# A change to a kernel

A Trainium2 kernel in raw Bass. Each change is traced through the code before it is run; then its result is given, and at the end why.

## The inputs

The reference program's inputs, by name, type and shape:

~~~text
x: float32 [8, 64, 256]
ctx_1024: float32 [8, 1024, 256]
mask_BxSxS2_ik1: int32 [8, 64, 1024]
L0_xattn_w_q: float32 [256, 256]
L0_xattn_w_k: float32 [256, 256]
L0_xattn_w_v: float32 [256, 256]
L0_xattn_w_o: float32 [256, 256]
L0_xattn_b_q: float32 [256]
L0_xattn_b_k: float32 [256]
L0_xattn_b_v: float32 [256]
L0_xattn_b_o: float32 [256]
L0_attn_log_dt: float32 [256, 1]
L0_attn_inv_w_real: float32 [256, 16]
L0_attn_w_imaginary: float32 [256, 16]
L0_attn_B: float32 [256, 16, 2]
L0_attn_P: float32 [1, 256, 16, 2]
L0_attn_C: float32 [256, 16, 2]
L0_attn_D: float32 [256]
L0_ffn_keys: float32 [16, 256]
L0_ffn_w1: float32 [16, 1024, 256]
L0_ffn_b1: float32 [16, 1024]
L0_ffn_w2: float32 [16, 256, 1024]
L0_ffn_b2: float32 [16, 256]
L0_ffn_rw: float32 [16, 256]
L0_ffn_rb: float32 [16]
L1_xattn_gamma: float32 [256]
L1_xattn_beta: float32 [256]
L1_attn_W_in: float32 [1024, 256]
L1_attn_W_out: float32 [256, 512]
L1_attn_W_sB: float32 [16, 512]
L1_attn_W_sC: float32 [16, 512]
L1_attn_W_sD1: float32 [128, 512]
L1_attn_W_sD2: float32 [512, 128]
L1_attn_conv_w: float32 [512, 1, 4]
L1_attn_conv_b: float32 [512]
L1_attn_A_param: float32 [512, 16]
L1_attn_D_param: float32 [512]
L1_ffn_gate_w: float32 [8, 256]
L1_ffn_wg: float32 [8, 128, 256]
L1_ffn_wu: float32 [8, 128, 256]
L1_ffn_wd: float32 [8, 256, 128]
L1_ffn_sg: float32 [128, 256]
L1_ffn_su: float32 [128, 256]
L1_ffn_sd: float32 [256, 128]
~~~

## The kernel

This version passes the check below. Parts that the changes do not touch are left out, as marked.

~~~python
from contextlib import ExitStack
import concourse.bass as bass
import numpy as np
from concourse import mybir
F32 = mybir.dt.float32
F32R = mybir.dt.float32r
I32 = mybir.dt.int32
ACT = mybir.ActivationFunctionType
ALU = mybir.AluOpType
AX = mybir.AxisListType
P = 128
B, S, D = 8, 64, 256
KEYS = 1024
# ... lines 14 to 17 left out
HEADS, DH = 16, 16
HPC = HEADS // DC
PAIRS, PAIR_W = HPC // 2, 2 * DH
EPS = 1e-5
NSTATE, MODES = 16, 5
# ... lines 23 to 31 left out
UNITS = FC
GS = 2
# ... lines 34 to 37 left out
KEYS_AT, VALUES_AT, NEXT_KEYS_AT = (0, 2), (1, 3, 4, 6), (5, 7)
G_BANKS, EARLY_B, EARLY_C = (3, 4, 5, 0), 4, 3
X_BANKS, X1_BANKS = (6, 7), (4, 5)
STACKS = D // 64
STAGE_AT, PHASE_AT, PLAN_END = 51 * 1024, 83 * 1024, 207 * 1024
def columns(widths):
    at, out = 0, {}
# ... lines 45 to 48 left out
FIRST, FIRST_W = columns([("wq", DC * 2 * D), ("bq", STACKS), ("wk", DC * D), ("bk", DC), ("wv", DC * D)])
TABLE, TABLE_W = columns([
    ("ident", P), ("quad", 4), ("pick", PAIR_W), ("before0", E0 * E0),
    ("before1", ROUTED1 * ROUTED1), ("ar", MODES), ("ai", MODES), ("cr", MODES), ("ci", MODES),
    ("alpha", B * MODES), ("beta", B * MODES), ("ones", P), ("minus_half", TC), ("minus_one", DC * MODES)])
LATER, LATER_W = columns([
# ... lines 55 to 59 left out
ROWS, ROWS_W = columns([("bv", D), ("bo", D), ("gamma", D), ("beta", D), ("rb", E0)])
# ... lines 61 to 65 left out
        self.eng, self.sem, self.count = eng, sem, 0
# ... lines 67 to 79 left out
def build(nc, d, out):
    ctx = ExitStack()
    with ctx:
        names = set()
        def sem(name):
            assert name not in names
            names.add(name)
            return ctx.enter_context(nc.semaphore(name))
# ... lines 88 to 99 left out
        rows = sb("common", "rows", [P, ROWS_W])
        b2 = sb("common", "b2", [E0, D])
        X = sb("common", "X", [P, TC, D])
# ... lines 103 to 124 left out
        k_stack = sb("phase", "k_stack", [P, STACKS, KEYS], F32R)
        V = sb("phase", "V", [P, KC, D])
        probs = [sb("phase", f"probs{k}", [P, KEYS]) for k in range(2)]
        probsT = [sb("phase", f"probsT{k}", [P, KC, PAIRS, P]) for k in range(DC)]
        q_part = [sb("phase", f"q_{n}", [P, STACKS, TOK], F32R) for n in ("hi", "lo")]
        q_stack = [sb("phase", f"q_stack_{n}", [P, STACKS, 4, S], F32R) for n in ("hi", "lo")]
        negmax_raw = [sb("phase", f"negmax_raw{k}", [P, 1]) for k in range(2)]
        negmax = [sb("phase", f"negmax{k}", [P, 1]) for k in range(2)]
        sums = [sb("phase", f"sums{k}", [P, PAIRS]) for k in range(DC)]
        inv_sums = [sb("phase", f"inv_sums{k}", [P, PAIRS]) for k in range(DC)]
        inv_diag = sb("phase", "inv_diag", [P, PAIRS, P])
# ... lines 136 to 196 left out
        f_lo = [sb("phase", f"f_lo{k}", [P, 3 * D], F32R) for k in range(FB)]
        x1_hi = sb("phase", "x1_hi", [P, DC, TOK], F32R)
        x1_lo = sb("phase", "x1_lo", [P, DC, TOK], F32R)
        act_f = [sb("phase", f"act_f{k}", [P, TOK]) for k in range(FB)]
        hid_f = [sb("phase", f"hid_f{k}", [P, TOK]) for k in range(FB)]
        hid_hi = [sb("phase", f"hid_hi{k}", [P, TOK], F32R) for k in range(FB)]
        hid_lo = [sb("phase", f"hid_lo{k}", [P, TOK], F32R) for k in range(FB)]
        logits1 = sb("phase", "logits1", [P, TC, ROUTED1])
        above1 = sb("phase", "above1", [P, TC, ROUTED1, ROUTED1])
        tied1 = sb("phase", "tied1", [P, TC, ROUTED1, ROUTED1])
        rank1 = sb("phase", "rank1", [P, TC, ROUTED1])
        best1 = sb("phase", "best1", [P, TC])
        gate1 = sb("phase", "gate1", [P, TC, E1])
        banks = ctx.enter_context(nc.psum_tensor("banks", [P, 8, 512], F32))
        def pb(i):
            return banks[:, i, :] if isinstance(i, int) else banks[:, bass.ds(i, 1), :].rearrange("p a n -> p (a n)")
        def two(i):
            return banks[:, 2 * i:2 * i + 2, :].rearrange("p a n -> p (a n)")
        loaded = {n: sem("loaded_" + n) for n in ("x", "first", "table", "later", "rows", "b2")}
        ctx_loaded = sem("ctx_loaded")
        raw_loaded = [sem(f"raw_loaded{k}") for k in range(2)]
        stored = sem("stored")
        dve_step, pool_step, act_step = sem("dve_step"), sem("pool_step"), sem("act_step")
        stats_ready, moments_ready, var_ready, rstd_ready, xn_ready = (
            sem(n) for n in ("stats_ready", "moments_ready", "var_ready", "rstd_ready", "xn_ready"))
        pair_var_ready, pair_rstd_ready = sem("pair_var_ready"), sem("pair_rstd_ready")
        xt_done, xt0_ready, xt1_ready = sem("xt_done"), sem("xt0_ready"), sem("xt1_ready")
        q_done, q_hi_ready, q_lo_ready, heads_ready = sem("q_done"), sem("q_hi_ready"), sem("q_lo_ready"), sem("heads_ready")
        w_hi_ready, w_lo_ready, ctx_hi_ready, ctx_lo_ready = (
            sem(n) for n in ("w_hi_ready", "w_lo_ready", "ctx_hi_ready", "ctx_lo_ready"))
        proj_done, k_hi_ready, piece_taken = sem("proj_done"), sem("k_hi_ready"), sem("piece_taken")
        scores_done, raw_max, max_ready, exp_done = sem("scores_done"), sem("raw_max"), sem("max_ready"), sem("exp_done")
        t_done, pt0_ready, pt1_ready = sem("t_done"), sem("pt0_ready"), sem("pt1_ready")
        quarter_done, masked_ready, attn_ready = sem("quarter_done"), sem("masked_ready"), sem("attn_ready")
        inverted, diag_ready, spread_taken, tile_added = (
            sem(n) for n in ("inverted", "diag_ready", "spread_taken", "tile_added"))
        out_done, x_updated = sem("out_done"), sem("x_updated")
        s4_norm = sem("s4_norm")
        s4_exp, taps_ready = sem("s4_exp"), sem("taps_ready")
        conv_ready, silu_ready, back_done = sem("conv_ready"), sem("silu_ready"), sem("back_done")
        hi_done, lo_done, x_hi_ready, x_lo_ready = sem("hi_done"), sem("lo_done"), sem("x_hi_ready"), sem("x_lo_ready")
        keys_ready, logits_done, ssq_ready = sem("keys_ready"), sem("logits_done"), sem("ssq_ready")
        centred, gate_exp, gate_ready = sem("centred"), sem("gate_exp"), sem("gate_ready")
        gate_turned, gateT_ready, bias_done, bias_added = (sem(n) for n in ("gate_turned", "gateT_ready", "bias_done", "bias_added"))
        up_done, gelu_done, h_hi_ready, h_ready = sem("up_done"), sem("gelu_done"), sem("h_hi_ready"), sem("h_ready")
        down_done, combined = sem("down_done"), sem("combined")
        ctxT2_loaded = [sem(f"ctxT2_loaded{p}") for p in range(TC)]
        ctxN2_loaded = [sem(f"ctxN2_loaded{p}") for p in range(TC)]
        mask_loaded = [sem(f"mask_loaded{p}") for p in range(TC)]
        maskneg_ready, scores2_done, max2_ready, exp2_done = (
            sem(n) for n in ("maskneg_ready", "scores2_done", "max2_ready", "exp2_done"))
        turned2, left2_ready, right2_ready, mixed_done = (sem(n) for n in ("turned2", "left2_ready", "right2_ready", "mixed_done"))
        mixed_taken = sem("mixed_taken")
        expa_ready, pads_ready, ag_done, a_ready, g_ready = (sem(n) for n in ("expa_ready", "pads_ready", "ag_done", "a_ready", "g_ready"))
        conv1_ready, a_silu, bc_done, bc_ready = (sem(n) for n in ("conv1_ready", "a_silu", "bc_done", "bc_ready"))
        low_done, low_ready, step_done, abs_ready, soft_ready, drive_ready = (
            sem(n) for n in ("low_done", "low_ready", "step_done", "abs_ready", "soft_ready", "drive_ready"))
        soft_taken, relu_ready, inject_free, step_taken = (
            sem(n) for n in ("soft_taken", "relu_ready", "inject_free", "step_taken"))
        Bbc_done, Cbc_done = (sem(n) for n in ("Bbc_done", "Cbc_done"))
        Bbc_ready = [sem(f"Bbc{s}_ready") for s in range(GS)]
# ... lines 258 to 272 left out
        def piece_at(b, step, last=False):
            return 8 * b + (3 + step - (last and step > NEXT_KEYS_AT[0]))
        block = ctx.enter_context(nc.Block())
        @block.sync
        def _(sp):
            sp.dma_start(X[:], d["x"].rearrange("(c p) n -> p c n", p=P)).then_inc(loaded["x"], 16)
# ... lines 279 to 281 left out
            sp.dma_start(rows[:], d["rows"]).then_inc(loaded["rows"], 16)
# ... lines 283 to 287 left out
            for k, pieces in enumerate((piece_at(B - 2, VALUES_AT[-1]), 8 * B)):
# ... lines 289 to 320 left out
            sp.dma_start(out.rearrange("(c p) n -> p c n", p=P), X[:]).then_inc(stored, 16)
            sp.wait_ge(stored, 16)
        @block.gpsimd
        def _(pool):
# ... lines 325 to 329 left out
            def split_heads(b):
                for g in range(STACKS):
                    pool.wait_ge(q_lo_ready, g + 1)
                    if not (isinstance(b, int) and b == 0):
                        pool.wait_ge(scores_done, 8 * b + (2 * g - 6))
                    for q, to in zip(q_part, q_stack):
                        last = nc.gpsimd.tensor_tensor(
                            to[:, g], over(q[:, g, bass.ds(b * S, S)], 4, 1).bitcast(F32), over(part(table, TABLE, "quad"), S, 2),
                            ALU.mult)
                    last.then_inc(heads_ready, 1)
            def diagonals(b, c):
                pool.wait_ge(inverted, DC * b + (c + 1))
                if not (isinstance(b, int) and b == 0 and c == 0):
                    pool.wait_ge(quarter_done, 8 * b + (PAIRS * c - 3))
                nc.gpsimd.tensor_tensor(inv_diag[:], over(ident, PAIRS, 1), over(inv_sums[c][:], P, 2), ALU.mult)\
# ... lines 345 to 350 left out
            def filter_taps():
                N, MN = DC * NSTATE, [P, MODES, DC * NSTATE]
                mul, add, sub = ALU.mult, ALU.add, ALU.subtract
# ... lines 354 to 387 left out
                pair = {n: part(later, LATER, n).rearrange("p (n two) -> p n two", two=2) for n in ("B", "C", "P")}
                re = {n: pair[n][:, :, 0] for n in pair}
                im = {n: pair[n][:, :, 1] for n in pair}
# ... lines 391 to 476 left out
            for j, n in enumerate(("wk", "wv")):
# ... lines 478 to 482 left out
            def split_low(e, k):
                for q in range(4):
                    cols = slice(q * QW, (q + 1) * QW)
# ... lines 486 to 529 left out
            order.step(nc.gpsimd.tensor_tensor(key_sq[:], keys3, keys3, ALU.mult))
            nc.gpsimd.tensor_scalar(key_sq[:], key_sq[:], -1.0, 0.0, ALU.mult, ALU.add).then_inc(keys_ready, 1)
# ... lines 532 to 535 left out
            def mask_term(p):
                pool.wait_ge(mask_loaded[p], 16)
                nc.gpsimd.tensor_scalar(mask[p][:].bitcast(F32), mask[p][:], 0, NEG * 16, ALU.is_equal, ALU.mult)\
# ... lines 539 to 559 left out
            def injected(m, first_chunk, last=False):
                for g in range(GROUPS):
# ... lines 562 to 568 left out
                    nc.gpsimd.tensor_tensor(inject[g % 2][:], Bbc[:, GS * g:GS * (g + 1), :],
                                            over(chunk_of(drive, m), GS, 1), ALU.mult).then_inc(inject_ready, 1)
                    if g == GROUPS // 2 and not last:
                        step_end(m + 1)
            def step_end(m):
# ... lines 574 to 578 left out
                nc.gpsimd.tensor_tensor(chunk_of(drive, m), chunk_of(delta, m), chunk_of(aT, m), ALU.mult).then_inc(drive_ready, 1)
# ... lines 580 to 596 left out
        def _(act):
            def transposed(k):
                act.wait_ge(xt_done, 2 * k - 1)
                nc.scalar.activation(xnT[:, 0, :], pb(0), ACT.Copy).then_inc(xt0_ready, 1)
            def token_high(k, in_banks, to, ready, low_ready):
                for c in range(DC):
                    act.wait_ge(xt_done, 2 * k - 1 + c)
                    nc.scalar.activation(to[:, c, :], pb(in_banks[c]), ACT.Copy).then_inc(ready, 1)
                act.wait_ge(low_ready, 1)
                nc.scalar.activation(xnT[:, 0, :], pb(in_banks[0]), ACT.Copy).then_inc(xt0_ready, 1)
            def context_high(b, k):
                act.wait_ge(ctx_loaded, 16 * b + 16)
                for c in range(DC):
                    nc.scalar.activation(ctx_hi[k][:, c, :], ctx_raw[:, c, :], ACT.Copy).then_inc(ctx_hi_ready, 1)
            def key_piece(piece, c, half):
                act.wait_ge(proj_done, piece)
                for g in range(2):
                    at = slice(64 * g, 64 * g + 64)
                    nc.scalar.activation(k_stack[at, DC * c + g, half * 512:(half + 1) * 512], pb(4)[at, :], ACT.Identity,
                                         bias=part(first, FIRST, "bk")[at, c:c + 1]).then_inc(k_hi_ready, 1)
            def batch(b, par, last):
                for i in range(8):
                    if i in KEYS_AT:
                        key_piece(piece_at(b, i), 1, KEYS_AT.index(i))
                    if i in NEXT_KEYS_AT and not last:
                        key_piece(piece_at(b, i), 0, NEXT_KEYS_AT.index(i))
                    if i >= 1:
# ... lines 624 to 636 stand in the diff
                nc.scalar.activation(probsT[c][:, KC // 2:KC, j, :], pb(6).rearrange("p (k n) -> p k n", n=P),
                                     ACT.Copy).then_inc(pt1_ready, 1)
            act.wait_ge(loaded["first"], 16)
            for j, n in enumerate(("wk", "wv")):
                nc.scalar.activation(w_kv[j][0][:], part(first, FIRST, n).rearrange("p (c n) -> p c n", c=DC), ACT.Copy)\
                    .then_inc(w_hi_ready, 1)
            transposed(1)
            context_high(0, 0)
            for g in range(STACKS):
                act.wait_ge(q_done, g + 1)
                nc.scalar.activation(q_part[0][:, g, :], pb(Q_BANKS[g]), ACT.Identity, bias=part(first, FIRST, "bq")[:, g:g + 1])\
                    .then_inc(q_hi_ready, 1)
            for half in range(2):
                key_piece(half + 1, 0, half)
            act.wait_ge(loaded["later"], 16)
            nc.scalar.activation(s4dt[:], part(later, LATER, "log_dt"), ACT.Exp).then_inc(s4_exp, 1)
            nc.scalar.activation(s4["ew"][:], part(later, LATER, "inv_w"), ACT.Exp).then_inc(s4_exp, 1)
            batch(0, 0, False)
            with act.Fori(0, B // 2 - 1) as n:
                for k in range(2):
                    batch(2 * n + (1 + k), 1 - k, False)
            batch(B - 1, 1, True)
            second_half(B - 1, 7)
            def split_high(e, half_e, k, q):
                if q == 0:
                    act.wait_ge(raw_loaded[k], 16 * half_e + 16)
                    if not (isinstance(e, int) and e < 2):
                        act.wait_ge(down_done, UNITS * (e - 1))
                cols = slice(q * QW, (q + 1) * QW)
# ... lines 666 to 673 left out
            def gelu(e, u):
                act.wait_ge(up_done, UNITS * e + (u + 1))
                if not (isinstance(e, int) and e == 0 and u < 2):
                    act.wait_ge(h_hi_ready, UNITS * e + (u - 1))
                    act.wait_ge(h_ready, UNITS * e + (u - 1))
                nc.scalar.activation(h_full[u % 2][:], pb(u % 2), ACT.Gelu,
                                     bias=part(later, LATER, "b1")[:, bass.ds(UNITS * e + u, 1)]).then_inc(gelu_done, 1)
            def pair_of_experts(n, is_first, is_last):
                for k in range(2):
                    e = 2 * n + k
                    for u in range(UNITS):
# ... lines 685 to 687 left out
                        if is_first and k == 0 and u == 0:
                            for t in range(TC):
                                if t:
                                    act.wait_ge(ssq_ready, t)
                                nc.scalar.activation(squares[:], xn[:, t, :], ACT.Square, accum_out=sumsq[:, t:t + 1])\
                                    .then_inc(ssq_ready, 1)
                        if is_first and k == 1 and u == 0:
                            act.wait_ge(centred, 1)
                            nc.scalar.activation(gate[:], logits[:], ACT.Exp).then_inc(gate_exp, 1)
# ... lines 697 to 706 left out
            def weights2(p):
                k = p % 2
                act.wait_ge(max2_ready, p + 1)
                nc.scalar.activation(probs2[k][:], probs2[k][:], ACT.Exp, bias=stat2[:, p, 0:1], scale=1.0 / 16,
                                     accum_out=stat2[:, p, 1:2]).then_inc(exp2_done, 1)
# ... lines 712 to 729 left out
            for m in range(CC):
                act.wait_ge(ag_done, m + 1)
                nc.scalar.activation(hidden[m // 2][:, m % 2, :], pb(2 + m), ACT.Identity, scale=conv_w[:, m, KER - 1:KER],
                                     bias=part(later, LATER, "conv_b")[:, m:m + 1]).then_inc(first_tap, 1)
# ... lines 734 to 739 left out
            nc.scalar.activation(exp_a[:], part(later, LATER, "a_param"), ACT.Exp, scale=-1.0).then_inc(expa_ready, 1)
            act.wait_ge(low_done, 1)
            nc.scalar.activation(lowT[:], pb(7), ACT.Copy).then_inc(low_ready, 1)
            def exp_of_step(m):
                act.wait_ge(abs_ready, m + 1)
                nc.scalar.activation(drive[:, m, :], drive[:, m, :], ACT.Exp, scale=-1.0).then_inc(exp_soft, 1)
            for m in range(CC):
                act.wait_ge(step_done, m + 1)
                nc.scalar.activation(drive[:, m, :], pb(2 + m), ACT.Abs, bias=part(later, LATER, "d_param")[:, m:m + 1])\
# ... lines 749 to 755 left out
            for m in range(CC):
                nc.scalar.activation(drive[:, m, :], drive[:, m, :], ACT.Ln, bias=ones[:, 0:1]).then_inc(soft_ready, 1)
# ... lines 758 to 761 left out
            def decays(m, first_chunk):
                for g in range(GROUPS):
# ... lines 764 to 768 left out
                    for s in range(GS):
                        last = nc.scalar.activation(
                            decay[g % 2][:, s, :].rearrange("p (b s) -> p b s", b=B)[:, :, 1:S],
                            row.rearrange("p (b s) -> p b s", b=B)[:, :, 1:S], ACT.Copy,
                            scale=exp_a[:, bass.ds(NSTATE * m + (GS * g + s), 1)])
# ... lines 774 to 814 left out
            nc.scalar.activation(logits1[:], logits1[:], ACT.Exp).then_inc(gate1_exp, 1)
# ... lines 816 to 822 left out
        def _(dve):
            order = Order(dve, dve_step)
            def norm_stats(k, t):
                nc.vector.bn_stats(stats[:, t, :], X[:, t, :]).then_inc(stats_ready, 1)
# ... lines 827 to 832 left out
            def norm_tile(k, t):
                dve.wait_ge(rstd_ready, norm_of(k, t))
                nc.vector.tensor_scalar(xn[:, t, :], X[:, t, :], moments[:, t, 0:1], rstd[:, t:t + 1],
                                        ALU.subtract, ALU.mult).then_inc(xn_ready, 1)
            def layer_norm(k):
                for i in range(TC + 3):
                    for stage, do in enumerate((norm_stats, norm_moments, norm_variance, norm_tile)):
# ... lines 840 to 856 left out
            dve.wait_ge(loaded["rows"], 16)
            dve.wait_ge(xn_ready, norm_of(1, TC - 1))
            nc.vector.tensor_tensor(X[:], X[:], over(part(rows, ROWS, "bo"), TC, 1), ALU.add).then_inc(tile_added, 1)
            bq, bk, bv = part(first, FIRST, "bq"), part(first, FIRST, "bk"), part(rows, ROWS, "bv")
            dve.wait_ge(loaded["first"], 16)
            for g in range(STACKS):
# ... lines 863 to 865 left out
            def key_piece(k_piece, c, half):
                cols = slice(half * 512, (half + 1) * 512)
                for g in range(2):
                    at, to = slice(64 * g, 64 * g + 64), slice(64 - 64 * g, 128 - 64 * g)
                    dve.wait_ge(k_hi_ready, 2 * k_piece + (g - 1))
                    last = nc.vector.scalar_tensor_tensor(
                        k_stack[to, DC * c + g, cols], pb(4)[at, :], bk[at, c:c + 1],
                        k_stack[at, DC * c + g, cols].bitcast(F32), ALU.add, ALU.subtract)
                last.then_inc(piece_taken, 1)
            def value_piece(piece, b, v):
                dve.wait_ge(proj_done, piece)
                if not (isinstance(b, int) and b == 0):
                    dve.wait_ge(quarter_done, 8 * b + (v - 3))
                nc.vector.tensor_tensor(V[:, 2 * v:2 * v + 2, :], pb(4).rearrange("p (k n) -> p k n", k=2), over(bv, 2, 1), ALU.add)\
                    .then_inc(piece_taken, 1)
            def invert_sums(b, c):
                dve.wait_ge(exp_done, 8 * b + PAIRS * (c + 1))
                if not (isinstance(b, int) and b == 0):
                    dve.wait_ge(diag_ready, DC * (b - 1) + (c + 1))
                nc.vector.reciprocal(inv_sums[c][:], sums[c][:]).then_inc(inverted, 1)
            def first_half(b, i):
                c, j = divmod(i, PAIRS)
                dve.wait_ge(t_done, 16 * b + 2 * i + 1)
                nc.vector.tensor_copy(probsT[c][:, 0:KC // 2, j, :], pb(5).rearrange("p (k n) -> p k n", n=P))\
                    .then_inc(pt0_ready, 1)
            def gather(b, par, c):
                dve.wait_ge(quarter_done, 8 * b + PAIRS * (c + 1))
                if not (isinstance(b, int) and b == 0 and c == 0):
                    dve.wait_ge(attn_ready, 2 * b + c)
                nc.vector.tensor_copy(own[:], pb(7)[:, P:2 * P].rearrange("p (h s) -> p h s", h=2)).then_inc(spread_taken, 1)
                dve.wait_ge(spread_taken, 2 * b + (c + 1))
                nc.vector.tensor_tensor(own[:], pb(7)[:, 0:P].rearrange("p (h s) -> p h s", h=2), own[:], ALU.mult)\
                    .then_inc(masked_ready, 1)
                dve.wait_ge(masked_ready, 2 * b + (c + 1))
                nc.vector.tensor_reduce(attn[:, c, par * S:(par + 1) * S], own[:].rearrange("p h s -> p s h"),
                                        AX.X, ALU.add).then_inc(attn_ready, 1)
            def add_tile(n):
                dve.wait_ge(out_done, n + 1)
# ... lines 904 to 909 stand in the diff
                    if i in KEYS_AT:
                        key_piece(4 * b + 3 + KEYS_AT.index(i), 1, KEYS_AT.index(i))
                    elif i in VALUES_AT[1:]:
                        value_piece(piece_at(b, i, last), b, VALUES_AT.index(i))
                    elif i in NEXT_KEYS_AT and not last:
                        key_piece(4 * b + 5 + NEXT_KEYS_AT.index(i), 0, NEXT_KEYS_AT.index(i))
                    if i == 5 and tile is not None:
                        add_tile(tile)
                    if i == 4:
# ... lines 919 to 930 stand in the diff
                        gather(b - 1, 1 - par, 0)
                    if i == 4 and later_one:
                        gather(b - 1, 1 - par, 1)
                    if i >= 1:
                        first_half(b, i - 1)
                    elif later_one:
                        first_half(b - 1, 7)
                    if last and 1 <= i < TC:
                        dve.wait_ge(tile_added, i + 1)
                        norm_begin(2, i - 1)
                    if last and 5 <= i < TC + 4:
                        norm_tile(2, i - 5)
            for half in range(2):
                key_piece(half + 1, 0, half)
            batch(0, 0, False)
            dve.wait_ge(s4_norm, 1)
            nc.vector.reciprocal(s4g[2][:], s4g[2][:]).then_inc(s4_norm, 1)
            with dve.Fori(0, B // 2 - 1) as n:
                batch(2 * n + 1, 1, False)
                batch(2 * n + 2, 0, False, n)
            batch(B - 1, 1, True)
            invert_sums(B - 1, 1)
            gather(B - 1, 1, 0)
            first_half(B - 1, 7)
            gather(B - 1, 1, 1)
            add_tile(TC - 1)
            dve.wait_ge(tile_added, TC + 1)
            dve.sem_inc(x_updated, 1)
# ... lines 959 to 965 left out
            for c in range(DC):
                order.step(nc.vector.tensor_scalar(conv[0][:, c, :], xnT[:, c, :], taps[:, 0, c:c + 1], None, ALU.mult))
                for l in range(1, B):
                    later_cols = conv[0][:, c, l * S:TOK]
                    ins = nc.vector.scalar_tensor_tensor(later_cols, xnT[:, c, 0:TOK - l * S], taps[:, l, c:c + 1],
                                                         later_cols, ALU.mult, ALU.add)
# ... lines 972 to 975 left out
            for h in range(2):
                dve.wait_ge(back_done, h + 1)
                last = nc.vector.tensor_tensor(X[:, 2 * h:2 * h + 2, :], X[:, 2 * h:2 * h + 2, :],
                                               pb(2 + h).rearrange("p (t n) -> p t n", t=2), ALU.add)
            last.then_inc(x_updated, 1)
            def top(values, n, before, count, greater, equal, place_of):
# ... lines 982 to 988 left out
                order.step(nc.vector.tensor_tensor(flat, flat, lower, ALU.mult))
# ... lines 990 to 992 left out
                order.step(nc.vector.tensor_reduce(place_of, greater, AX.X, ALU.add))
                order.step(nc.vector.tensor_scalar(place_of, place_of, float(count), None, ALU.is_lt))
            def router():
# ... lines 996 to 998 left out
                order.step(nc.vector.tensor_tensor(rb, pb(2)[:, TC * E0:(TC + 1) * E0], part(rows, ROWS, "rb"), ALU.add))
# ... lines 1000 to 1004 left out
                order.step(nc.vector.tensor_reduce(best[:], logits[:], AX.X, ALU.max))
                nc.vector.tensor_tensor(logits[:], logits[:], over(best[:], E0, 2), ALU.subtract).then_inc(centred, 1)
                yield
            def router_end():
                dve.wait_ge(gate_exp, 1)
                order.step(nc.vector.tensor_tensor(gate[:], gate[:], rank[:], ALU.mult))
                order.step(nc.vector.tensor_reduce(best[:], gate[:], AX.X, ALU.add))
                order.step(nc.vector.reciprocal(best[:], best[:]))
                nc.vector.tensor_tensor(gate[:], gate[:], over(best[:], E0, 2), ALU.mult).then_inc(gate_ready, 1)
                dve.wait_ge(gate_ready, 1)
            def split_hidden(e, u):
                dve.wait_ge(gelu_done, UNITS * e + (u + 1))
                if not (isinstance(e, int) and e == 0 and u < 4):
# ... lines 1018 to 1022 left out
            def combine(e, k, is_first):
# ... lines 1024 to 1026 left out
                for t in range(TC):
                    y = pb(4 + 2 * k + t // 2)[:, (t % 2) * D:(t % 2 + 1) * D]
                    last = nc.vector.scalar_tensor_tensor(X[:, t, :], y, gate[:, t, bass.ds(e, 1)], X[:, t, :],
                                                          ALU.mult, ALU.add)
                last.then_inc(combined, 1)
            def pair_of_experts(n, is_first):
                for k in range(2):
                    e = 2 * n + k
                    for u in range(UNITS):
# ... lines 1036 to 1042 left out
                        if is_first and k == 1 and u == 7:
                            dve.wait_ge(bias_done, 1)
                            dve.wait_ge(combined, 1)
                            order.step(nc.vector.tensor_tensor(
                                X[:], X[:], banks[:, 2:4, :].rearrange("p a (t n) -> p (a t) n", n=D), ALU.add))
# ... lines 1048 to 1060 left out
            def greatest(p):
# ... lines 1062 to 1066 left out
                order.step(nc.vector.tensor_tensor(probs2[k][:], two(k), mask[p][:].bitcast(F32), ALU.add))
                order.step(nc.vector.tensor_reduce(stat2[:, p, 0:1], probs2[k][:], AX.X, ALU.max))
                nc.vector.tensor_scalar(stat2[:, p, 0:1], stat2[:, p, 0:1], -1.0 / 16, None, ALU.mult).then_inc(max2_ready, 1)
# ... lines 1070 to 1074 left out
            def normalise(p):
# ... lines 1076 to 1079 left out
                nc.vector.tensor_scalar(mixed, pb(6)[:, 0:D], stat2[:, p, 1:2], None, ALU.mult).then_inc(mixed_taken, 1)
# ... lines 1081 to 1085 left out
                order.step(nc.vector.tensor_scalar(mixed, mixed, moments[:, p, 0:1], stat2[:, p, 3:4],
                                                   ALU.subtract, ALU.mult))
                order.step(nc.vector.tensor_tensor(mixed, mixed, part(rows, ROWS, "gamma"), ALU.mult))
                order.step(nc.vector.tensor_tensor(mixed, mixed, part(rows, ROWS, "beta"), ALU.add))
                order.mark(nc.vector.tensor_tensor(X[:, p, :], X[:, p, :], mixed, ALU.add))
# ... lines 1091 to 1109 left out
            for m in range(CC):
# ... lines 1111 to 1113 left out
                for k in range(KER - 1):
                    ins = nc.vector.scalar_tensor_tensor(y, a_pad[:, m, :, k:k + S], conv_w[:, m, k:k + 1], y, ALU.mult, ALU.add)
# ... lines 1116 to 1125 left out
            def first_step_end(m):
# ... lines 1127 to 1131 left out
                nc.vector.tensor_tensor(drive[:, m, :], delta[:, m, :], aT[:, m, :], ALU.mult).then_inc(drive_ready, 1)
# ... lines 1133 to 1147 left out
            def chunk(tile, m):
                return tile[:, m, :] if isinstance(m, int) else tile[:, bass.ds(m, 1), :].rearrange("p c n -> p (c n)")
            def gated(m, last=False):
                dve.wait_ge(y_ready, m + 1)
                if not isinstance(m, int) or m:
                    dve.wait_ge(gated_ready, 2 * m)
                nc.vector.scalar_tensor_tensor(acc[:], chunk(aT, m), d_param[:, bass.ds(m, 1)], pb(m + 2),
                                               ALU.mult, ALU.add).then_inc(gated_ready, 1)
# ... lines 1156 to 1159 left out
                nc.vector.tensor_tensor(gated_sum[:], acc[:], chunk(gT, m), ALU.mult).then_inc(gated_ready, 1)
            def states(m, first_chunk):
                for g in range(GROUPS):
# ... lines 1163 to 1166 left out
                    nc.vector.tensor_tensor_scan(hidden[g % 2][:].rearrange("p g n -> p (g n)"),
                                                 decay[g % 2][:].rearrange("p g n -> p (g n)"),
                                                 inject[g % 2][:].rearrange("p g n -> p (g n)"),
                                                 0.0, ALU.mult, ALU.add).then_inc(scanned, 1)
# ... lines 1171 to 1176 left out
                    nc.vector.tensor_tensor(shown[g % 2][:], hidden[g % 2][:], Cbc[:, GS * g:GS * (g + 1), :], ALU.mult)\
# ... lines 1178 to 1187 left out
            for h in range(2):
                dve.wait_ge(out1_done, h + 1)
                last = nc.vector.tensor_copy(X[:, 2 * h:2 * h + 2, :], pb(6 + h).rearrange("p (t n) -> p t n", t=2))
# ... lines 1191 to 1195 left out
            def centre_logits():
                dve.wait_ge(logits1_done, 1)
                raw_logits = pb(6)[:, 0:TC * ROUTED1].rearrange("p (t e) -> p t e", t=TC)
                order.step(nc.vector.tensor_reduce(best1[:], raw_logits, AX.X, ALU.max))
                nc.vector.tensor_tensor(logits1[:], raw_logits, over(best1[:], ROUTED1, 2), ALU.subtract).then_inc(centred1, 1)
                nc.vector.memset(gate1[:], 1.0).then_inc(gate1_ready, 1)
            def route():
                dve.wait_ge(gate1_exp, 1)
                order.step(nc.vector.tensor_reduce(best1[:], logits1[:], AX.X, ALU.add))
                order.step(nc.vector.reciprocal(best1[:], best1[:]))
                order.step(nc.vector.tensor_tensor(logits1[:], logits1[:], over(best1[:], ROUTED1, 2), ALU.mult))
                yield from top(logits1[:], ROUTED1, "before1", TOP1, above1[:], tied1[:], rank1[:])
                dve.wait_ge(gate1_ready, 1)
                nc.vector.tensor_tensor(gate1[:, :, 0:ROUTED1], logits1[:], rank1[:], ALU.mult).then_inc(gate1_ready, 1)
                dve.wait_ge(gate1_ready, 2)
            def hidden1(n, k):
                dve.wait_ge(silu1_ready, FB * n + (k + 1))
                dve.wait_ge(down1_done, FB * n + (k + 1))
                nc.vector.tensor_tensor(hid_f[k][:], act_f[k][:], pb(2 * k + 1), ALU.mult).then_inc(hid_ready, 1)
# ... lines 1215 to 1219 left out
            def combine1(n, k):
                dve.wait_ge(down1_done, FB * n + (FB + k + 1))
                dve.wait_ge(combined1, FB * n + (k + 1))
                for t in range(TC):
                    y = pb(6 + t // 2)[:, (t % 2) * D:(t % 2 + 1) * D]
                    last = nc.vector.scalar_tensor_tensor(X[:, t, :], y, gate1[:, t, bass.ds(FB * n + k, 1)], X[:, t, :],
                                                          ALU.mult, ALU.add)
# ... lines 1227 to 1253 left out
        def _(pe):
            def mm(o, lhsT, rhs, start, stop):
                return nc.tensor.matmul(o, lhsT, rhs, start=start, stop=stop)
            def weights(tile, layout, name, parts):
                return part(tile, layout, name).rearrange("p (c n) -> p c n", c=parts)
            def transpose_tokens(k, tiles=range(TC), in_banks=(0, 1)):
                for t in tiles:
                    pe.wait_ge(xn_ready, norm_of(k, t))
                    for c in range(DC):
                        done = nc.tensor.transpose(pb(in_banks[c])[:, t * P:(t + 1) * P], xn[:, t, c * P:(c + 1) * P], ident)
                        if t == TC - 1:
                            done.then_inc(xt_done, 1)
# ... lines 1266 to 1271 left out
            for g in range(STACKS):
                for i in range(DC):
                    last = mm(pb(Q_BANKS[g]), wq[:, i, g * P:(g + 1) * P], xnT[:, i, :], i == 0, i == DC - 1)
                last.then_inc(q_done, 1)
            def three(o, a, b):
                passes = [(a[x][i], b[y][i]) for i in range(DC) for x, y in ((0, 0), (0, 1), (1, 0))]
                for n, (x, y) in enumerate(passes):
                    last = mm(o, x, y, n == 0, n == len(passes) - 1)
                return last
            def project_keys(piece, b, par, c, half):
                pe.wait_ge(ctx_lo_ready, DC * b + DC)
                if not (isinstance(piece, int) and piece == 1):
                    pe.wait_ge(piece_taken, piece - 1)
                w = [[w_kv[0][x][:, i, c * P:(c + 1) * P] for i in range(DC)] for x in range(2)]
                ctx = [[of[par][:, i, half * 512:(half + 1) * 512] for i in range(DC)] for of in (ctx_hi, ctx_lo)]
                three(pb(4), w, ctx).then_inc(proj_done, 1)
            def project_values(piece, b, par, v):
                pe.wait_ge(piece_taken, piece - 1)
# ... lines 1290 to 1294 left out
            def turn(b, i):
                pe.wait_ge(exp_done, 8 * b + (i + 1))
                for half in range(2):
                    if not (isinstance(b, int) and b == 0 and i == 0):
                        pe.wait_ge(pt1_ready if half else pt0_ready, 8 * b + i)
                    for k in range(KC // 2):
                        kc = half * (KC // 2) + k
                        last = nc.tensor.transpose(pb(5 + half)[:, k * P:(k + 1) * P],
                                                   probs[i % 2][:, kc * P:(kc + 1) * P], ident)
                    last.then_inc(t_done, 1)
            def weigh(b, c, q):
                pe.wait_ge(piece_taken, piece_at(b, VALUES_AT[q], isinstance(b, int) and b == B - 1))
                if q == 0:
                    pe.wait_ge(pt0_ready, 8 * b + PAIRS * (c + 1))
                    pe.wait_ge(pt1_ready, 8 * b + PAIRS * (c + 1))
                    pe.wait_ge(diag_ready, DC * b + (c + 1))
                    if not (isinstance(b, int) and b == 0 and c == 0):
                        pe.wait_ge(masked_ready, DC * b + c)
                    for j in range(PAIRS):
                        mm(pb(7)[PAIR_W * j:PAIR_W * (j + 1), P:2 * P], part(table, TABLE, "pick"), inv_diag[:, j, :], True, True)
                for kc in (2 * q, 2 * q + 1):
                    for j in range(PAIRS):
                        at = c * P + PAIR_W * j
                        last = mm(pb(7)[PAIR_W * j:PAIR_W * (j + 1), 0:P], V[:, kc, at:at + PAIR_W],
                                  probsT[c][:, kc, j, :], kc == 0, kc == KC - 1)
                last.then_inc(quarter_done, 1)
            def project_out(n):
                pe.wait_ge(attn_ready, 4 * n + 4)
                wo = weights(later, LATER, "wo", DC)
# ... lines 1324 to 1329 stand in the diff
                    g = i // 2
                    piece = piece_at(b, i, last)
                    if i in KEYS_AT:
                        project_keys(piece, b, par, 1, KEYS_AT.index(i))
                    elif i in VALUES_AT:
# ... lines 1335 to 1349 stand in the diff
                        weigh(b - 1, 0, 3)
                    elif 1 <= i < 5 and later_one:
                        weigh(b - 1, 1, i - 1)
                    elif i >= 5:
                        weigh(b, 0, i - 5)
                    if i >= 1:
                        turn(b, i - 1)
                    elif later_one:
                        turn(b - 1, 7)
                    if i == 5 and tile is not None:
                        pe.wait_ge(tile_added, tile + 2)
                        weigh(b, 0, 0)
            pe.wait_ge(w_lo_ready, 2)
            pe.wait_ge(loaded["later"], 16)
            for half in range(2):
                project_keys(half + 1, 0, 0, 0, half)
            batch(0, 0, False)
            with pe.Fori(0, B // 2 - 1) as n:
                batch(2 * n + 1, 1, False)
                batch(2 * n + 2, 0, False, n)
            batch(B - 1, 1, True)
            weigh(B - 1, 0, 3)
            turn(B - 1, 7)
            for q in range(4):
                weigh(B - 1, 1, q)
            transpose_tokens(2, range(TC - 1))
            project_out(TC - 1)
            transpose_tokens(2, [TC - 1])
# ... lines 1378 to 1386 left out
            def up(e, k, u):
                if u == 0:
                    pe.wait_ge(lo_done, 4 * e + 2)
                if not (isinstance(e, int) and e == 0 and u < 2):
                    pe.wait_ge(gelu_done, UNITS * e + (u - 1))
                passes = []
                for c in range(DC):
                    cols = slice(c * F0 + u * P, c * F0 + (u + 1) * P)
                    passes += [(w_hi[k][:, cols], x_hi[:, c, :]), (w_hi[k][:, cols], x_lo[:, c, :]),
                               (w_lo[k][:, cols], x_hi[:, c, :])]
                for i, (w, x) in enumerate(passes):
                    last = mm(pb(u % 2), w, x, i == 0, i == len(passes) - 1)
                last.then_inc(up_done, 1)
            def down(e, k, u):
                pe.wait_ge(h_ready, UNITS * e + (u + 1))
                if u == 0:
                    pe.wait_ge(lo_done, 4 * e + 4)
                    if not (isinstance(e, int) and e < 2):
                        pe.wait_ge(combined, e - 1)
                cols = slice(EW // 2 + u * D, EW // 2 + (u + 1) * D)
                for t in range(TC):
                    tok = slice(t * P, (t + 1) * P)
# ... lines 1409 to 1411 left out
                    for i, (h, w) in enumerate(passes):
                        last = mm(o, h, w, u == 0 and i == 0 and t % 2 == 0, u == UNITS - 1 and i == 2 and t % 2 == 1)
                last.then_inc(down_done, 1)
            def route():
# ... lines 1416 to 1418 left out
                for t in range(TC):
                    for c in range(DC):
                        mm(pb(2)[:, t * E0:(t + 1) * E0], xnT[:, c, t * P:(t + 1) * P], key_sum[:, c, :], c == 0, c == DC - 1)
                for c in range(DC):
                    last = mm(pb(2)[:, TC * E0:(TC + 1) * E0], ones, key_sq[:, c, :], c == 0, c == DC - 1)
                last.then_inc(logits_done, 1)
            def pair_of_experts(n, is_first, is_last):
                for k in range(2):
                    e = 2 * n + k
                    for u in range(UNITS):
# ... lines 1429 to 1440 left out
                        if is_first and k == 1 and u == 5:
                            pe.wait_ge(gateT_ready, 1)
                            pe.wait_ge(loaded["b2"], 16)
                            for t in range(TC):
                                last = mm(pb(2 + t // 2)[:, (t % 2) * D:(t % 2 + 1) * D], gateT[:, t, :], b2[:], True, True)
# ... lines 1446 to 1455 left out
            def score2(p):
# ... lines 1457 to 1460 left out
                for half in range(2):
                    for c in range(DC):
                        for b in range(2):
                            last = mm(pb(2 * k + half)[64 * b:64 * b + 64, :], xnT[:, c, p * P + S * b:p * P + S * (b + 1)],
                                      ctxT2[p][:, b, c, half * 512:(half + 1) * 512], c == 0, c == DC - 1)
                last.then_inc(scores2_done, 1)
            def turn2(p):
                pe.wait_ge(exp2_done, p + 1)
                for half in range(2):
                    if p:
                        pe.wait_ge(right2_ready if half else left2_ready, p)
                    for j in range(KC // 2):
                        kc = half * (KC // 2) + j
                        last = nc.tensor.transpose(pb(4 + half)[:, j * P:(j + 1) * P], probs2[p % 2][:, kc * P:(kc + 1) * P], ident)
                    last.then_inc(turned2, 1)
            def mix2(p):
# ... lines 1477 to 1481 left out
                for kc in range(KC):
                    for b in range(2):
                        last = mm(pb(6)[64 * b:64 * b + 64, 0:D], probsT2[:, kc, S * b:S * (b + 1)], ctxN2[p][:, b, kc, :],
# ... lines 1485 to 1499 left out
            def project_in(o, m):
                for c in range(DC):
                    last = mm(o, w_in[:, c, m * P:(m + 1) * P], xnT[:, c, :], c == 0, c == DC - 1)
# ... lines 1503 to 1506 left out
            def project_low(m):
                pe.wait_ge(a_silu, m + 1)
                return mm(pb(7), w_sd1[:, m, :], aT[:, m, :], m == 0, m == CC - 1)
            def project_bc(m):
                return mm(pb(6)[0:2 * NSTATE, :], w_sbc[:, m, :], aT[:, m, :], m == 0, m == CC - 1)
# ... lines 1512 to 1520 left out
            for m in range(CC):
                pe.wait_ge(a_ready, m + 1)
                mm(pb(2 + m), w_sd2[:, m * P:(m + 1) * P], lowT[:], True, True).then_inc(step_done, 1)
# ... lines 1524 to 1534 left out
            def broadcast(row, o):
                return mm(o, two_hot[:, row:row + 1].broadcast_to([4 * NSTATE, P]), bc[:], True, True)
# ... lines 1537 to 1546 left out
            def sum_states(m, g):
                pe.wait_ge(shown_ready, GROUPS * m + (g + 1))
                for s in range(GS):
                    last = mm(pb(m + 2), ident, shown[g % 2][:, s, :], g == 0 and s == 0, g == GROUPS - 1 and s == GS - 1)
# ... lines 1551 to 1555 left out
            def project_out1(m, last):
                pe.wait_ge(gated_ready, 2 * m + 2)
                for t in range(TC):
                    done = mm(pb(6 + t // 2)[:, (t % 2) * D:(t % 2 + 1) * D], gated_sum[:, t * P:(t + 1) * P],
                              w_out[:, bass.ds(m * D, D)], False, last and t % 2 == 1)
                    if last and t % 2:
                        done.then_inc(out1_done, 1)
                if not last:
                    done.then_inc(projected, 1)
# ... lines 1565 to 1578 left out
            for t in range(TC):
                last = mm(pb(6 + t // 2)[:, (t % 2) * D:(t % 2 + 1) * D], ident, X[:, t, :], t % 2 == 0, False)
# ... lines 1581 to 1595 left out
            def down1(n, k):
                pe.wait_ge(hid_lo_ready, FB * n + (k + 1))
                pe.wait_ge(combined1, FB * n + (k + 1))
                for t in range(TC):
                    tok = slice(t * P, (t + 1) * P)
                    hi, lo, w_hi_, w_lo_ = hid_hi[k][:, tok], hid_lo[k][:, tok], f_hi[k][:, 2 * D:3 * D], f_lo[k][:, 2 * D:3 * D]
                    for i, (h, w) in enumerate(((hi, w_hi_), (hi, w_lo_), (lo, w_hi_))):
                        last = mm(pb(6 + t // 2)[:, (t % 2) * D:(t % 2 + 1) * D], h, w, i == 0, i == 2)
# ... lines 1604 to 1617 left out
            for t in range(TC):
                for c in range(DC):
                    last = mm(pb(6)[:, t * ROUTED1:(t + 1) * ROUTED1], xnT[:, c, t * P:(t + 1) * P], gate_w[:, c, :],
# ... lines 1621 to 1625 left out
def _tables():
# ... lines 1627 to 1632 left out
    pick = p[None, :PAIR_W] // DH == p[:, None] // S
# ... lines 1634 to 1653 left out
def _layouts(x, ctx_1024, mask_BxSxS2_ik1, **w):
# ... lines 1655 to 1667 left out
    out["first"] = side(FIRST, {
        "wq": weight("L0_xattn_w_q").reshape(P, DC, STACKS, 1, 64).repeat(2, axis=3), "wk": weight("L0_xattn_w_k"), "wv": weight("L0_xattn_w_v"),
        "bq": g["L0_xattn_b_q"].reshape(STACKS, 1, 64).repeat(2, axis=1).reshape(STACKS, P).T, "bk": rows_in(g["L0_xattn_b_k"])})
# ... lines 1671 to 1682 left out
    row = np.concatenate([g["L0_xattn_b_v"], g["L0_xattn_b_o"], g["L1_xattn_gamma"], g["L1_xattn_beta"], g["L0_ffn_rb"]])
    out["rows"] = np.ascontiguousarray(np.broadcast_to(row, (P, ROWS_W)))
# ... lines 1685 to 1705 left out
~~~

## The check

Each version is built for the chip and then run in the instruction-level simulator with its race detector on. The run must end, and the outputs must be finite and agree with the reference within bounds. A version can fail by a data race, a semaphore race, a deadlock, NaN or inf, wrong values, a read of memory that it has not written, or a refusal by the build. The simulator fills memory that was never written with NaN and refuses most reads of bytes that still belong to an earlier tile.

## Change 1, to the kernel above

~~~diff
--- before.py
+++ after.py
@@ -624,13 +624,17 @@
                         second_half(b, i - 1)
                     elif not (isinstance(b, int) and b == 0):
                         second_half(b - 1, 7)
-                    act.wait_ge(max_ready, 8 * b + (i + 1))
-                    if i >= 2 or not (isinstance(b, int) and b == 0):
-                        act.wait_ge(t_done, 16 * b + 2 * (i - 1))
-                    nc.scalar.activation(probs[i % 2][:], two(i % 2), ACT.Exp, bias=negmax[i % 2][:], scale=0.25,
-                                         accum_out=sums[i // PAIRS][:, i % PAIRS:i % PAIRS + 1]).then_inc(exp_done, 1)
+                    if i % 2 == 0:
+                        for pair in (i, i + 1):
+                            exponentials(b, pair)
                     if i == 2 and not last:
                         context_high(b + 1, 1 - par)
+            def exponentials(b, i):
+                act.wait_ge(max_ready, 8 * b + (i + 1))
+                if i >= 2 or not (isinstance(b, int) and b == 0):
+                    act.wait_ge(t_done, 16 * b + 2 * (i - 1))
+                nc.scalar.activation(probs[i % 2][:], two(i % 2), ACT.Exp, bias=negmax[i % 2][:], scale=0.25,
+                                     accum_out=sums[i // PAIRS][:, i % PAIRS:i % PAIRS + 1]).then_inc(exp_done, 1)
             def second_half(b, i):
                 c, j = divmod(i, PAIRS)
                 act.wait_ge(t_done, 16 * b + 2 * i + 2)
@@ -904,6 +908,13 @@
                 dve.wait_ge(tile_added, n + 1)
                 to = X[:, n, :] if isinstance(n, int) else X[:, bass.ds(n, 1), :].rearrange("p t n -> p (t n)")
                 nc.vector.tensor_tensor(to, to, pb(7)[:, 256:512], ALU.add).then_inc(tile_added, 1)
+            def greatest_score(b, i):
+                dve.wait_ge(scores_done, 8 * b + (i + 1))
+                nc.vector.tensor_reduce(negmax_raw[i % 2][:], two(i % 2),
+                                        AX.X, ALU.max, negate=True).then_inc(raw_max, 1)
+                dve.wait_ge(raw_max, 8 * b + (i + 1))
+                nc.vector.tensor_scalar(negmax[i % 2][:], negmax_raw[i % 2][:], 0.25, None, ALU.mult)\
+                    .then_inc(max_ready, 1)
             def batch(b, par, last, tile=None):
                 later_one = not (isinstance(b, int) and b == 0)
                 for i in range(8):
@@ -919,12 +930,9 @@
                         invert_sums(b, 0)
                     if i == 0 and later_one:
                         invert_sums(b - 1, 1)
-                    dve.wait_ge(scores_done, 8 * b + (i + 1))
-                    nc.vector.tensor_reduce(negmax_raw[i % 2][:], two(i % 2),
-                                            AX.X, ALU.max, negate=True).then_inc(raw_max, 1)
-                    dve.wait_ge(raw_max, 8 * b + (i + 1))
-                    nc.vector.tensor_scalar(negmax[i % 2][:], negmax_raw[i % 2][:], 0.25, None, ALU.mult)\
-                        .then_inc(max_ready, 1)
+                    if i % 2 == 0:
+                        for pair in (i, i + 1):
+                            greatest_score(b, pair)
                     if i == VALUES_AT[0]:
                         value_piece(piece_at(b, i), b, 0)
                     if i == 0 and later_one:
@@ -1324,6 +1332,20 @@
                 for c in range(DC):
                     last = mm(pb(7)[:, 256:512], attn[:, c, :], wo[:, c, :], c == 0, c == DC - 1)
                 last.then_inc(out_done, 1)
+            def score_stack(b, g):
+                pe.wait_ge(heads_ready, STACKS * b + (g + 1))
+                pe.wait_ge(piece_taken, 8 * b + 2 if g < 2 else piece_at(b, KEYS_AT[1]))
+                if g or not (isinstance(b, int) and b == 0):
+                    pe.wait_ge(exp_done, 8 * b + 2 * g)
+                for swap in range(2):
+                    for n, q in enumerate(q_stack):
+                        for pair in range(2):
+                            for half in range(2):
+                                rows = slice(64 * (half ^ swap) + PAIR_W * pair, 64 * (half ^ swap) + PAIR_W * (pair + 1))
+                                done = mm(pb(2 * pair + half), q[rows, g, 2 * pair:2 * pair + 2, :],
+                                          k_stack[rows, g, half * 512:(half + 1) * 512], swap == n == 0, swap == n == 1)
+                            if swap == n == 1:
+                                done.then_inc(scores_done, 1)
             def batch(b, par, last, tile=None):
                 later_one = not (isinstance(b, int) and b == 0)
                 for i in range(8):
@@ -1335,15 +1357,8 @@
                         project_values(piece, b, par, VALUES_AT.index(i))
                     elif not last:
                         project_keys(piece, b + 1, 1 - par, 0, NEXT_KEYS_AT.index(i))
-                    pe.wait_ge(heads_ready, STACKS * b + (g + 1))
-                    pe.wait_ge(piece_taken, 8 * b + 2 if g < 2 else piece_at(b, KEYS_AT[1]))
-                    if later_one or i >= 2:
-                        pe.wait_ge(exp_done, 8 * b + (i - 1))
-                    for half in range(2):
-                        for n, q in enumerate(q_stack):
-                            done = mm(pb(2 * (i % 2) + half), q[:, g, 2 * (i % 2):2 * (i % 2) + 2, :],
-                                      k_stack[:, g, half * 512:(half + 1) * 512], n == 0, n == 1)
-                    done.then_inc(scores_done, 1)
+                    if i % 2 == 0:
+                        score_stack(b, g)
                     if i == 5 and tile is not None:
                         project_out(tile)
                     elif i == 0 and later_one:
~~~

### Trace

1. The hunks in order.
- ACT `batch`: the exponential moves into `exponentials(b, i)`, called for `i` and `i + 1` at even `i`. It touches `probs`, `negmax`, `sums`, banks 0-3, `max_ready`, `t_done` and `exp_done`.
- DVE: `greatest_score(b, i)` is split out.
- DVE `batch`: `greatest_score` is called twice at even `i`. It touches banks 0-3, `negmax_raw`, `negmax`, `scores_done`, `raw_max` and `max_ready`.
- PE: `score_stack(b, g)` is new. It has K=32 matmuls from `rows` of `q_stack` and `k_stack` into banks 0-3.
- PE `batch`: the K=128 score matmuls and their waits go, and `score_stack` runs at even `i`.

2. ACT counts. At b=0, step 0, exponentials 0 and 1 wait `max_ready` 1 and 2 with no `t_done` wait. At step 2 they wait `max_ready` 3 and 4 and `t_done` 2 and 4. `t_done` 4 is `turn(0, 1)`, which PE issues at step 2 after `score_stack(0, 1)`. That stack waits `exp_done` 2, which was met at step 0. At b=3, step 0, exponential 1 waits `t_done` 48, which is `turn(2, 7)`. PE issues that at the same step after a stack waiting `exp_done` 24, and `second_half(2, 7)` already waits 48. At step 6, exponential 7 waits `t_done` 16b+12, which is `turn(b, 5)` at PE step 6. No cycle appears.

3. Could ACT overwrite `probs` or `sums` early? `probs[1]` for pair i+1 was last read by `turn(b, i-1)`, and `t_done` 16b+2i is exactly that turn. `sums[0]` is rewritten at the next batch's step 0. That write waits `max_ready` from a DVE instruction issued behind `invert_sums(b, 0)`, on what the Trainium skill calls a strict FIFO queue. `invert_sums(b, 0)` waits `exp_done` 8b+4, available since ACT step 2. The waits cover both buffers.

4. DVE. `greatest_score(b, i+1)` waits `scores_done` 8b+i+2. `score_stack` increments once per `pair` under `if swap == n == 1`, which is two per stack and eight per batch. `raw_max` and `max_ready` still rise by one per pair, so the numbers match. Is `negmax[0]` rewritten while exponential i-2 reads it? The scores of stack g start after `exp_done` 8b+2g, so exponentials through i-1 are done before `scores_done` can rise. Closed by `pe.wait_ge(exp_done, 8 * b + 2 * g)`.

5. DVE's position in its step. At step 4 it waits `exp_done` 8b+4, then scores 8b+5 and 8b+6. After those come `gather(b-1, 1-par, 1)` on `quarter_done` 8b and `first_half(b, 3)`. PE step 4 issues the piece, `score_stack(b, 2)`, `weigh(b-1, 1, 3)` and `turn(b, 3)` in that order. `value_piece` 0 at step 1 now follows both maxima, and its `project_values` also sits behind the stack. No circular wait is found among the printed lines. Pool's `split_heads` waits `scores_done` 8b+2g-6, which now arrives no later than before. The order of the pool batch loop is left out.

6. First use of banks 2 and 3. At b=0, g=0 all four banks are written with no `exp_done` wait. Could the q reads still be running there? `Q_BANKS` is left out. The stack waits `piece_taken` 2. DVE's pieces 1 and 2 are issued after its loop over STACKS, and they wait `k_hi_ready` from ACT pieces issued after all four `q_hi` activations. Both queues are strict FIFO, so those reads precede `piece_taken` 2.

7. `k_stack` lifetimes. For g<2 the wait is 8b+2; for g of 2 or 3 it is `piece_at(b, 2)` = 8b+5, also in the last batch. Next-batch keys for c=0 are projected at steps 5 and 7, behind the stacks of steps 0 and 2 on PE. The c=1 pieces at steps 0 and 2 of the next batch follow the stacks of steps 4 and 6. `key_piece` waits `proj_done` from later matmuls, and the Trainium skill's TensorE page says matmuls complete in program order. These lifetimes hold.

8. Arithmetic. `rows` is 64*(half^swap)+32*pair, with starts 0, 32, 64 and 96. These are legal row tiles with K=32, M=128 and N=512. `q[rows, g, 2*pair:2*pair+2, :]` holds two heads of 16 dims, the 32 rows a head mask leaves in each 64-row half; the `quad` table line is left out. `swap` adds the other half, so hi and lo key rows both count, and `n` adds both q parts. Each bank gets four matmuls. The flags `swap == n == 0` and `swap == n == 1` are chained comparisons, true for (0,0) and (1,1) only. One start and one stop per bank is right. The local name `rows` shadows the SBUF tile only inside `score_stack`.

9. Row tiles and banks. With swap=0 the four matmuls go bank 0 from row 0, bank 1 from row 64, bank 2 from row 32 and bank 3 from row 96, twice (n=0, 1). With swap=1, bank 0 is written from row 64, bank 1 from row 0, bank 2 from row 96 and bank 3 from row 32. Does anything order bank 0's write from row 0 (swap 0, n 1) before its write from row 64 (swap 1, n 0)? Between them are three matmuls and no wait; PE queue order is all there is.

10. Is queue order enough there? The Trainium skill's PSUM page says different row tiles may not access one bank at the same time, that software must synchronise them, and that such writes raised `PSUM_COLLISION` or gave silently wrong sums. The TensorE page has row-tile matmuls starting about 4 ns apart and running together. In favour of the change, row 64 is busy with bank 1 until after row 0, started earlier with the same N, has streamed into bank 0. For bank 1, row 0 frees first, but its matmul starts behind bank 0's from row 64. Banks 2 and 3 follow the same pattern. So the rotation probably separates streams in time, but no semaphore does. The point stays open against a detector that goes by ordering.

11. Step 4's increments sit on the half=1 matmul, from another row tile than half=0. In-order completion covers half=0.

12. Counts, lifetimes, deadlock and values close on the printed lines. The remaining exposure is one accumulation group per bank fed from two row tiles with no wait between the `swap` passes. A check that treats row tiles as unordered would report a PSUM bank conflict in the first `score_stack(0, 0)`; one that goes by streaming time or PE order would let it through. The forecast leans narrowly to the conflict.

Verdict before the run: it fails with a data race (chance of passing: 45 in 100).

### Result

The version failed with a data race.

~~~text
PsumBankConflict: PSUM bank conflict (core 0): PE WRITE(banks) and the earlier PE WRITE(banks) both use PSUM bank 0, partitions 0-31, and nothing orders them: the earlier instruction is PE instruction #39 and engine PE is only synchronized with PE instructions through #28. PSUM collision: two Tensor Engine matmuls from different row tiles (stationary operands at SBUF partitions 0 and 64, tiling mode 32x128) write the same PSUM bank quadrant (partitions 0-127 and 0-127) without ordering. The PE array runs different row tiles of one tiling mode concurrently; on trn2 this is NRT error 1004 (PSUM_COLLISION) at 4 or more fp32 columns per matmul and silently wrong sums at 1-2 columns.
Prior Instruction I-4074 :  PE Matmult out=[dt.float32@banks_set:[[4096, 128], [1, 512]]] in=[dt.float32r@k_stack_77_set:[[4096, 32], [1, 512]], dt.float32r@q_stack_lo_86_set:[[1024, 32], [1, 128]]] start_tensor_calc=False stop_tensor_calc=False tile_size=(32, 128) tile_position=(0, 0) 
Current Instruction I-4078 :  PE Matmult out=[dt.float32@banks_set:[[4096, 128], [1, 512]]] in=[dt.float32r@k_stack_77_set+262144:[[4096, 32], [1, 512]], dt.float32r@q_stack_hi_85_set+65536:[[1024, 32], [1, 128]]] start_tensor_calc=False stop_tensor_calc=False tile_size=(32, 128) tile_position=(64, 0) 
~~~

## Trying a fix

Steps 9, 10 and 12 found it: I-4074 is bank 0's swap 0, `q_stack_lo` write from row 0, and I-4078 its swap 1, `q_stack_hi` write from row 64. Synchronisation reaches only #28, not #39. A PE wait between the passes must cover all four banks.

~~~diff
--- before.py
+++ after.py
@@ -227,4 +227,5 @@
         proj_done, k_hi_ready, piece_taken = sem("proj_done"), sem("k_hi_ready"), sem("piece_taken")
         scores_done, raw_max, max_ready, exp_done = sem("scores_done"), sem("raw_max"), sem("max_ready"), sem("exp_done")
+        stack_swap = sem("stack_swap")
         t_done, pt0_ready, pt1_ready = sem("t_done"), sem("pt0_ready"), sem("pt1_ready")
         quarter_done, masked_ready, attn_ready = sem("quarter_done"), sem("masked_ready"), sem("attn_ready")
@@ -1347,4 +1348,7 @@
                             if swap == n == 1:
                                 done.then_inc(scores_done, 1)
+                    if swap == 0:
+                        done.then_inc(stack_swap, 1)
+                        pe.wait_ge(stack_swap, STACKS * b + (g + 1))
             def batch(b, par, last, tile=None):
                 later_one = not (isinstance(b, int) and b == 0)
~~~

The last swap 0 matmul raises `stack_swap` once per stack, and PE waits `STACKS * b + (g + 1)` before swap 1. In-order matmul completion lets it cover all eight. Between stacks, `exp_done` reaches back through `max_ready` and `scores_done`. The producer precedes its wait, so no cycle arises. One more semaphore and the unseen Pool order are small risks; a hidden second fault is the larger one. Chance of passing: 87 in 100.

The patched version passed the check.

The run confirms that the `stack_swap` wait orders the passes for the check; the patched version was not run on a chip. It cures the fault and keeps the K=32 stacks and the pairing. It gives up overlap between the passes: bank 0's swap 1 also waits for swap 0 in banks 1, 2 and 3. The forecast's hidden second fault did not appear.

## Why change 1 failed

The deciding rule stands in the message and in the Trainium skill's PSUM page: different row tiles must not write one bank at the same time, and software must order them. The removed code used K=128 matmuls, so it had no separate row tiles.

A chip may be exposed: the skill gives measured error 1004 for unsynchronised row tiles. Whether these two matmuls, with three others between them, would overlap on a chip was not run.

The trace in hindsight. The forecast was right, by the right cause. Steps 9, 10 and 12 decided it, and they hold. Step 10's "the rotation probably separates streams in time" was a guess about timing that no run tests; the result settles only that the checker takes neither that rotation nor PE queue order as ordering between row tiles. Step 8 rested on the left-out `quad` line; the patched version's pass supports its reading of the head masks and flags. Step 5 left the Pool batch loop open; that pass shows no deadlock there in the simulator.

To carry over. When matmuls use row tiles, list for every PSUM bank and 32-partition quadrant the row starts that write it. Wherever that start changes within one tiling mode, require a semaphore wait, direct or through other engines, or an explicit drain, that covers the earlier write, since PE queue order does not count between row tiles of one tiling mode.
